# Embedding lookups, pairwise feature dot products and a three-layer top network

A Trainium2 kernel in raw Bass, and a series of changes to it. Each change is traced through the code, then its result is given.

Ten small tables are looked up as one-hot matmuls: each table arrives by DMA in `raw`, the scalar engine writes its rounded part to `hi`, the vector engine writes the remainder to `lo`, and the tensor engine multiplies both by `onehot` slots, or by `onehot_last` for the last chunk. The other 17 tables are gathered into `rows_sb` from the gpsimd queue, transposed through the two `rowsT` banks and split the same way into `embT`. For each of four batch tiles, eight gram steps alternate between the two halves of `gram`; the scalar and vector engines copy the diagonal blocks out, and the vector engine sums, transposes and packs 351 pair products into `feats`, which a three-layer network in `mlp` turns into `y_sb`. The scalar, vector and tensor engines walk one list, `SCHEDULE`, in the same order, and counting semaphores order each hand-over. Tensors made with `sel` serve only the selection phase, and those allocated after `selecting.close()` reuse their bytes.

## The inputs

The reference program's inputs, by name, type and shape:

~~~text
dense_ctx: float32 [512, 16]
ids: int32 [512, 27]
tbl_0: float32 [1250, 128]
tbl_1: float32 [1000, 128]
tbl_2: float32 [12500, 128]
tbl_3: float32 [1250, 128]
tbl_4: float32 [125000, 128]
tbl_5: float32 [1000, 128]
tbl_6: float32 [12500, 128]
tbl_7: float32 [1000, 128]
tbl_8: float32 [1000, 128]
tbl_9: float32 [1250, 128]
tbl_10: float32 [1000, 128]
tbl_11: float32 [12500, 128]
tbl_12: float32 [12500, 128]
tbl_13: float32 [12500, 128]
tbl_14: float32 [12500, 128]
tbl_15: float32 [1250, 128]
tbl_16: float32 [1000, 128]
tbl_17: float32 [1000, 128]
tbl_18: float32 [1250, 128]
tbl_19: float32 [12500, 128]
tbl_20: float32 [12500, 128]
tbl_21: float32 [1250, 128]
tbl_22: float32 [1250, 128]
tbl_23: float32 [1250, 128]
tbl_24: float32 [1250, 128]
tbl_25: float32 [1000, 128]
tbl_26: float32 [1250, 128]
W_top1: float32 [367, 512]
b_top1: float32 [512]
W_top2: float32 [512, 256]
b_top2: float32 [256]
W_top3: float32 [256, 1]
~~~

## The kernel

This version passes the check below.

~~~python
from contextlib import ExitStack
import concourse.bass as bass
import concourse.mybir as mybir
import numpy as np
FP32 = mybir.dt.float32
FP32R = mybir.dt.float32r
INT32 = mybir.dt.int32
ALU = mybir.AluOpType
ACT = mybir.ActivationFunctionType
P = 128
BATCH = 512
DIM = 128
ROWS = [1250, 1000, 12500, 1250, 125000, 1000, 12500, 1000, 1000, 1250, 1000, 12500, 12500, 12500,
        12500, 1250, 1000, 1000, 1250, 12500, 12500, 1250, 1250, 1250, 1250, 1000, 1250]
NF = len(ROWS)
DENSE = 16
H1, H2 = 512, 256
TILES = BATCH // P
CHUNK = 125
SELECTED = sorted(sorted(range(NF), key=lambda f: (ROWS[f], f))[:10], key=lambda f: (ROWS[f], f))
LOOKED_UP = [f for f in range(NF) if f not in SELECTED]
SLOTS = LOOKED_UP + SELECTED
NS, NL = len(SELECTED), len(LOOKED_UP)
CHUNKS = [ROWS[f] // CHUNK for f in SELECTED]
MAX_CHUNKS = max(CHUNKS)
FIRST_CHUNK = [sum(CHUNKS[:k]) for k in range(NS + 1)]
FIRST_ONEHOT = [FIRST_CHUNK[k] - k for k in range(NS + 1)]
CHUNK_OF = [FIRST_CHUNK[k] + c for k in range(NS) for c in range(CHUNKS[k] - 1)]
SIZES = sorted(set(CHUNKS))
PER_BANK = 4
LOOKUP_GROUPS = [list(range(g, min(g + PER_BANK, NL))) for g in range(0, NL, PER_BANK)]
NG = len(LOOKUP_GROUPS)
QUAD = 32
SIDE = P // QUAD
GROUPS = P // SIDE
STEP_GROUPS = 4
STEPS = GROUPS // STEP_GROUPS
HALF_STEPS = STEPS // 2
WIDTH = 4
def pack_plan():
    steps, pairs = [], []
    blocks = range(1, NF, WIDTH)
    for b0 in blocks:
        rows = min(WIDTH, NF - b0)
        steps.append(("rectangle", b0, rows, b0))
        pairs += [(a, b) for b in range(b0, b0 + rows) for a in range(b0)]
    for r in range(1, WIDTH):
        inner = [b0 for b0 in blocks if b0 + r < NF]
        steps.append(("triangles", r, len(inner), r))
        pairs += [(b0 + x, b0 + r) for b0 in inner for x in range(r)]
    return steps, pairs
def pair_views(square, kind, at, count, width):
    if kind == "rectangle":
        ba = square[:, at * QUAD:(at + count) * QUAD].rearrange("p (r x) -> p r x", x=QUAD)
        ab = square[:, 0:width * QUAD].rearrange("p (x r) -> p r x", r=QUAD)
        return ba[:, :, 0:width], ab[:, at:at + count, :]
    diagonal = WIDTH * (QUAD + 1)
    first = (1 + at) * QUAD + 1
    ba = square[:, first:first + diagonal * count].rearrange("p (i y) -> p i y", y=diagonal)
    first = QUAD + 1 + at
    ab = square[:, first:first + diagonal * count].rearrange("p (i y) -> p i y", y=diagonal)
    ab = ab[:, :, 0:WIDTH * QUAD].rearrange("p i (x y) -> p i x y", y=QUAD)
    return ba[:, :, 0:width], ab[:, :, 0:width, 0]
PACKING, PAIRS = pack_plan()
NPAIRS = NF * (NF - 1) // 2
FEATURES = NPAIRS + DENSE
K1 = -(-FEATURES // P)
K2, K3 = H1 // P, H2 // P
WRITTEN = [sum(count * width for *_, count, width in PACKING[:n]) for n in range(len(PACKING) + 1)]
PACKED_BY = [min(n for n, w in enumerate(WRITTEN) if w >= min((k + 1) * P, NPAIRS)) for k in range(K1)]
ROOM = WIDTH * (QUAD + 1) * -(-NF // WIDTH) + 2 * QUAD + 1
WARM_UP = 10
KEEP_BUSY = 4
LATE = 1
SPREAD = {0: [1] * 5 + [0] * 3, 1: [1] * 5 + [0] * 3, 2: [1] * 5 + [0] * 3, 3: [0] * 8}
MLP_AT = {1: {4: ["features"], 5: ["layer1"], 6: ["layer2"], 7: ["layer3"]},
          2: {4: ["features"], 5: ["layer1"], 6: ["layer2"], 7: ["layer3"]},
          3: {-1: ["features", "layer1", "layer2", "layer3"]}}
ACT_QUADS = [2] * 8
ONEHOT_RING = 7
RAW_RING = 3
TABLE_RING = 2
BY_SCALAR = 2
IDS_RING = 3
ROWS_RING = 7
def feature_rows():
    at = []
    for a, b in PAIRS:
        i, j = sorted((SLOTS[a], SLOTS[b]))
        at.append(j * (j - 1) // 2 + i)
    return at + list(range(NPAIRS, FEATURES))
def act_blocks(n):
    return n // STEPS * sum(ACT_QUADS) + sum(ACT_QUADS[:n % STEPS])
def dve_blocks(n):
    return SIDE * n - act_blocks(n)
def schedule():
    lookups = [("transpose", t, g) for t in range(TILES) for g in range(NG)]
    order = []
    def add(*steps):
        for step in steps:
            if step[0] == "gram" and step[2] == 0:
                while lookups and lookups[0][1] <= step[1]:
                    order.append(lookups.pop(0))
            order.append(step)
    def add_lookups():
        order.append(lookups.pop(0))
    for k in range(NS):
        add(("select", k))
        if k >= LATE:
            add_lookups()
    for t in range(TILES):
        during = MLP_AT.get(t, {})
        add(*[(stage, t - 1) for stage in during.get(-1, [])])
        for c in range(STEPS):
            add(("gram", t, c))
            for _ in range(SPREAD[t][c]):
                if lookups and lookups[0][1] <= t + 1:
                    add_lookups()
            add(*[(stage, t - 1) for stage in during.get(c, [])])
    add(*[(stage, TILES - 1) for stage in ("features", "layer1", "layer2", "layer3")])
    return order
SCHEDULE = schedule()
def tower(nc, dense, ids, ids_rows, tables, w1, b1, w2, b2, w3, out):
    with ExitStack() as ctx:
        def sb(name, shape, dt=FP32):
            return ctx.enter_context(nc.sbuf_tensor(name, shape, dt))
        selecting = ExitStack()
        def sel(name, shape, dt=FP32):
            return selecting.enter_context(nc.sbuf_tensor(name, shape, dt))
        def ps(name, shape):
            return ctx.enter_context(nc.psum_tensor(name, shape, FP32))
        def sem(name):
            return ctx.enter_context(nc.semaphore(name))
        ids_sb = sb("ids_sb", [P, TILES, NF], INT32)
        rows_sb = sb("rows_sb", [P, ROWS_RING, PER_BANK, DIM])
        embT = sb("embT", [P, TILES, GROUPS, 2, SIDE, QUAD], FP32R)
        identity = sb("identity", [P, P])
        zero = sb("zero", [P, 1])
        feats = sb("feats", [P, 2, K1 * P])
        y_sb = sb("y_sb", [1, BATCH])
        w3_sb = sb("w3_sb", [P, K3])
        b1_sb = sb("b1_sb", [P, K2])
        b2_sb = sb("b2_sb", [P, K3])
        ids_all = sel("ids_all", [CHUNK, IDS_RING, BATCH], INT32)
        raw = sel("raw", [CHUNK, RAW_RING, MAX_CHUNKS * DIM])
        hi = sel("hi", [CHUNK, TABLE_RING, MAX_CHUNKS * DIM], FP32R)
        lo = sel("lo", [CHUNK, TABLE_RING, MAX_CHUNKS * DIM], FP32R)
        onehot = sel("onehot", [CHUNK, ONEHOT_RING, BATCH], FP32R)
        onehot_last = sel("onehot_last", [CHUNK, 2, BATCH], FP32R)
        number_i = sel("number_i", [CHUNK, 2, MAX_CHUNKS], INT32)
        number = sel("number", [CHUNK, 2, MAX_CHUNKS])
        minus_last = sel("minus_last", [CHUNK, 2])
        selecting.close()
        w1_sb = sb("w1_sb", [P, K1, H1])
        w2_sb = sb("w2_sb", [P, K2, H2])
        blocks = sb("blocks", [P, GROUPS, 2, NF])
        sums = sb("sums", [P, GROUPS, NF])
        square = sb("square", [P, ROOM])
        featsT = sb("featsT", [P, K1 * P])
        h1T = sb("h1T", [P, K2 * P])
        h2T = sb("h2T", [P, K3 * P])
        rowsT = ps("rowsT", [P, 2, BATCH])
        gram = ps("gram", [P, 2, 2, BATCH])
        mlp = ps("mlp", [P, 2, BATCH])
        ids_in = sem("ids_in")
        gathered = [[sem(f"gathered_{t}_{g}") for g in range(NG)] for t in range(TILES)]
        table_in = [sem(f"table_in_{r}") for r in range(RAW_RING)]
        ids_all_in = [sem(f"ids_all_in_{r}") for r in range(IDS_RING)]
        w_in = sem("w_in")
        dense_in = [sem(f"dense_in_{t}") for t in range(2)]
        out_done = sem("out_done")
        setup = sem("setup")
        number_done = sem("number_done")
        low_padded = sem("low_padded")
        pad_done = sem("pad_done")
        hi_done = sem("hi_done")
        lo_done = sem("lo_done")
        negated = sem("negated")
        onehot_done = sem("onehot_done")
        distance_done = sem("distance_done")
        last_done = sem("last_done")
        chunk_used = sem("chunk_used")
        transposed = sem("transposed")
        lookups_read = sem("lookups_read")
        selected_read = sem("selected_read")
        gram_full = sem("gram_full")
        blocks_act = sem("blocks_act")
        blocks_dve = sem("blocks_dve")
        lookups_low = sem("lookups_low")
        summed = sem("summed")
        square_done = sem("square_done")
        packed = sem("packed")
        featsT_full = sem("featsT_full")
        featsT_done = sem("featsT_done")
        l1_full = sem("l1_full")
        h1_done = sem("h1_done")
        l2_full = sem("l2_full")
        h2_done = sem("h2_done")
        l3_full = sem("l3_full")
        y_done = sem("y_done")
        def block_in(n, q):
            rows = gram[q * QUAD:(q + 1) * QUAD, n % 2, :, :].rearrange("p b (g m x) -> p (b g) m x", m=2, x=P)
            return rows[:, :, :, q * QUAD:q * QUAD + NF]
        def block_out(c, q):
            return blocks[q * QUAD:(q + 1) * QUAD, c * STEP_GROUPS:(c + 1) * STEP_GROUPS, :, :]
        block = ctx.enter_context(nc.Block())
        @block.sync
        def _(sp):
            def load_selected(k):
                f, n = SELECTED[k], CHUNKS[k]
                if k >= IDS_RING:
                    sp.wait_ge(onehot_done, FIRST_ONEHOT[k - IDS_RING + 1])
                    sp.wait_ge(distance_done, k - IDS_RING + 1)
                sp.dma_start(ids_all[:, k % IDS_RING, :],
                             ids_rows[f:f + 1, :].broadcast_to([CHUNK, BATCH])).then_inc(ids_all_in[k % IDS_RING], 16)
                if k < BY_SCALAR:
                    return
                if k >= RAW_RING:
                    sp.wait_ge(hi_done, 2 * (k - RAW_RING + 1))
                    sp.wait_ge(lo_done, 2 * (k - RAW_RING + 1))
                sp.dma_start(raw[:, k % RAW_RING, 0:n * DIM],
                             tables[f].rearrange("(p c) d -> p (c d)", c=n)).then_inc(table_in[k % RAW_RING], 16)
            sp.dma_start(ids_sb[:, :, :], ids).then_inc(ids_in, 16)
            load_selected(0)
            load_selected(1)
            load_selected(2)
            for dst, src in ((w3_sb, w3), (b1_sb, b1), (b2_sb, b2)):
                sp.dma_start(dst[:, :], src).then_inc(w_in, 16)
            def load_dense(t):
                if t >= 2:
                    sp.wait_ge(featsT_full, t - 1)
                sp.dma_start(feats[:, t % 2, NPAIRS:FEATURES], dense[t * P:(t + 1) * P, :]).then_inc(dense_in[t % 2], 16)
            load_dense(0)
            load_dense(1)
            for k in range(3, NS):
                load_selected(k)
            sp.wait_ge(chunk_used, FIRST_CHUNK[NS])
            sp.dma_start(w1_sb[:, :, :], w1.rearrange("(k p) n -> p k n", p=P)).then_inc(w_in, 16)
            sp.dma_start(w2_sb[:, :, :], w2.rearrange("(k p) n -> p k n", p=P)).then_inc(w_in, 16)
            load_dense(2)
            load_dense(3)
            sp.wait_ge(y_done, TILES)
            sp.dma_start(out.rearrange("n o -> o n"), y_sb[:, :]).then_inc(out_done, 16)
            sp.wait_ge(out_done, 16)
        @block.gpsimd
        def _(pool):
            for n, chunks in enumerate(SIZES):
                pool.iota(number_i[:, n, 0:chunks], pattern=[[1, chunks]], base=0,
                          channel_multiplier=chunks).then_inc(setup, 1)
            pool.memset(identity[:, :], 0.0).then_inc(setup, 1)
            pool.memset(zero[:, :], 0.0).then_inc(setup, 1)
            constants = len(SIZES) + 2
            pool.wait_ge(setup, constants)
            pool.affine_select(out=identity[:, :], in_=identity[:, :], compare_op=ALU.not_equal, fill=1.0,
                               base=0, pattern=[[-1, P]], channel_multiplier=1).then_inc(setup, 1)
            pool.wait_ge(ids_in, 16)
            for t in range(TILES):
                for g, group in enumerate(LOOKUP_GROUPS):
                    n = t * NG + g
                    if n >= ROWS_RING:
                        pool.wait_ge(transposed, n - ROWS_RING + 1)
                    for x, slot in enumerate(group):
                        f = LOOKED_UP[slot]
                        pool.indirect_dma_start(
                            rows_sb[:, n % ROWS_RING, x, :], None, tables[f],
                            bass.IndirectOffsetOnAxis(ap=ids_sb[:, t, f:f + 1], axis=0),
                        ).then_inc(gathered[t][g], 16)
        SETUP = len(SIZES) + 3
        def halves(width):
            return (0, width // 2), (width // 2, width)
        @block.scalar
        def _(act):
            def split_hi(k):
                n, r = CHUNKS[k], k % TABLE_RING
                act.wait_ge(table_in[k % RAW_RING], 16 * (k // RAW_RING + 1))
                if k >= TABLE_RING:
                    act.wait_ge(chunk_used, FIRST_CHUNK[k - TABLE_RING + 1])
                for first, last in halves(n * DIM):
                    act.activation(hi[:, r, first:last], raw[:, k % RAW_RING, first:last], ACT.Copy).then_inc(hi_done, 1)
            def read_selected(k):
                act.wait_ge(chunk_used, FIRST_CHUNK[k + 1])
                for part in range(2):
                    act.activation(embT[:, :, :, part, :, NL + k].rearrange("p t g s -> p t s g"),
                                   gram[:, k % 2, part, :].rearrange("p (t s g) -> p t s g", t=TILES, s=SIDE),
                                   ACT.Copy).then_inc(selected_read, 1)
            def read_lookups(t, g):
                group = LOOKUP_GROUPS[g]
                act.wait_ge(transposed, t * NG + g + 1)
                act.activation(embT[:, t, :, 0, :, group[0]:group[-1] + 1].rearrange("p g s f -> p f s g"),
                               rowsT[:, (t * NG + g) % 2, 0:len(group) * P].rearrange(
                                   "p (f s g) -> p f s g", s=SIDE, g=GROUPS),
                               ACT.Copy).then_inc(lookups_read, 1)
            for k in range(BY_SCALAR):
                f, n = SELECTED[k], CHUNKS[k]
                act.dma_start(raw[:, k, 0:n * DIM], tables[f].rearrange("(p c) d -> p (c d)", c=n)).then_inc(table_in[k], 16)
            def select_last(k):
                act.wait_ge(ids_all_in[k % IDS_RING], 16 * (k // IDS_RING + 1))
                size = SIZES.index(CHUNKS[k])
                if k >= 2:
                    act.wait_ge(chunk_used, FIRST_CHUNK[k - 1])
                act.activation(onehot_last[:, k % 2, :], ids_all[:, k % IDS_RING, :], ACT.Abs,
                               bias=minus_last[:, size:size + 1]).then_inc(distance_done, 1)
                act.wait_ge(distance_done, k + 1)
                act.activation(onehot_last[:, k % 2, :], onehot_last[:, k % 2, :], ACT.Relu,
                               bias=1.0, scale=-1.0).then_inc(last_done, 1)
            act.wait_ge(setup, SETUP)
            for t in range(TILES):
                pads = embT[:, t, :, 1, :, NF:QUAD]
                act.activation(pads, zero[:, 0:1].unsqueeze(2).unsqueeze(3).broadcast_to([P, GROUPS, SIDE, QUAD - NF]),
                               ACT.Copy).then_inc(low_padded, 1)
            split_hi(0)
            split_hi(1)
            act.wait_ge(number_done, len(SIZES))
            for n, chunks in enumerate(SIZES):
                act.activation(minus_last[:, n:n + 1], number[:, n, chunks - 1:chunks], ACT.Copy,
                               scale=-1.0).then_inc(negated, 1)
            act.wait_ge(negated, len(SIZES))
            select_last(0)
            for step in SCHEDULE:
                if step[0] == "select":
                    if step[1] + 1 < NS:
                        select_last(step[1] + 1)
                    read_selected(step[1])
                    if step[1] + 2 < NS:
                        split_hi(step[1] + 2)
                elif step[0] == "transpose":
                    read_lookups(step[1], step[2])
                elif step[0] == "gram":
                    _, t, c = step
                    n = t * STEPS + c
                    act.wait_ge(gram_full, n + 1)
                    if t and c % HALF_STEPS == 0:
                        act.wait_ge(summed, 2 * (t - 1) + c // HALF_STEPS + 1)
                    for q in range(ACT_QUADS[c]):
                        act.activation(block_out(c, q), block_in(n, q), ACT.Copy).then_inc(blocks_act, 1)
                elif step[0] == "layer1":
                    t = step[1]
                    act.wait_ge(w_in, 16 * 5)
                    if t:
                        act.wait_ge(l2_full, K3 * t)
                    for m in range(K2):
                        if m % 2 == 0:
                            act.wait_ge(l1_full, 2 * t + m // 2 + 1)
                        act.activation(h1T[:, m * P:(m + 1) * P], mlp[:, m // 2, (m % 2) * P:(m % 2 + 1) * P],
                                       ACT.Relu, bias=b1_sb[:, m:m + 1]).then_inc(h1_done, 1)
                elif step[0] == "layer2":
                    t = step[1]
                    if t:
                        act.wait_ge(l3_full, t)
                    for m in range(K3):
                        act.wait_ge(l2_full, K3 * t + m + 1)
                        act.activation(h2T[:, m * P:(m + 1) * P], mlp[:, m, 0:P], ACT.Relu,
                                       bias=b2_sb[:, m:m + 1]).then_inc(h2_done, 1)
        @block.vector
        def _(dve):
            dve.wait_ge(setup, SETUP)
            for n, chunks in enumerate(SIZES):
                dve.tensor_copy(number[:, n, 0:chunks], number_i[:, n, 0:chunks]).then_inc(number_done, 1)
            def split_lo(k):
                n, r = CHUNKS[k], k % TABLE_RING
                for h, (first, last) in enumerate(halves(n * DIM)):
                    dve.wait_ge(hi_done, 2 * k + h + 1)
                    dve.tensor_tensor(lo[:, r, first:last], raw[:, k % RAW_RING, first:last],
                                      hi[:, r, first:last], ALU.subtract).then_inc(lo_done, 1)
            def select(k):
                size = SIZES.index(CHUNKS[k])
                dve.wait_ge(ids_all_in[k % IDS_RING], 16 * (k // IDS_RING + 1))
                for c in range(CHUNKS[k] - 1):
                    n = FIRST_ONEHOT[k] + c
                    if n >= ONEHOT_RING:
                        dve.wait_ge(chunk_used, CHUNK_OF[n - ONEHOT_RING] + 1)
                    dve.tensor_scalar(onehot[:, n % ONEHOT_RING, :], ids_all[:, k % IDS_RING, :],
                                      number[:, size, c:c + 1], None, ALU.is_equal).then_inc(onehot_done, 1)
            dve.wait_ge(number_done, len(SIZES))
            for t in range(TILES):
                dve.memset(embT[:, t, :, 0, :, NF:QUAD].bitcast(FP32), 0.0).then_inc(pad_done, 1)
            dve.memset(feats[:, :, FEATURES:K1 * P], 0.0).then_inc(pad_done, 1)
            for step in SCHEDULE:
                if step[0] == "select":
                    select(step[1])
                    if step[1] == 0:
                        split_lo(0)
                    if step[1] + 1 < NS:
                        split_lo(step[1] + 1)
                elif step[0] == "transpose":
                    _, t, g = step
                    n = t * NG + g
                    slots = slice(LOOKUP_GROUPS[g][0], LOOKUP_GROUPS[g][-1] + 1)
                    dve.wait_ge(lookups_read, n + 1)
                    dve.tensor_tensor(embT[:, t, :, 1, :, slots].rearrange("p g s f -> p f s g"),
                                      rowsT[:, n % 2, 0:len(LOOKUP_GROUPS[g]) * P].rearrange(
                                          "p (f s g) -> p f s g", s=SIDE, g=GROUPS),
                                      embT[:, t, :, 0, :, slots].rearrange("p g s f -> p f s g"),
                                      ALU.subtract).then_inc(lookups_low, 1)
                elif step[0] == "gram":
                    _, t, c = step
                    n = t * STEPS + c
                    dve.wait_ge(gram_full, n + 1)
                    if t and c % HALF_STEPS == 0:
                        dve.wait_ge(summed, 2 * (t - 1) + c // HALF_STEPS + 1)
                    for q in range(ACT_QUADS[c], SIDE):
                        dve.tensor_copy(block_out(c, q), block_in(n, q)).then_inc(blocks_dve, 1)
                    if (c + 1) % HALF_STEPS:
                        continue
                    dve.wait_ge(blocks_act, act_blocks(n + 1))
                    dve.wait_ge(blocks_dve, dve_blocks(n + 1))
                    if t:
                        dve.wait_ge(square_done, t)
                    half = slice((c + 1 - HALF_STEPS) * STEP_GROUPS, (c + 1) * STEP_GROUPS)
                    dve.scalar_tensor_tensor(sums[:, half, :], blocks[:, half, 0, :], 0.5, blocks[:, half, 1, :],
                                             ALU.mult, ALU.add).then_inc(summed, 1)
                    if c < STEPS - 1:
                        continue
                    dve.wait_ge(summed, 2 * (t + 1))
                    if t:
                        dve.wait_ge(packed, len(PACKING) * t)
                    dve.transpose(square[:, 0:NF * QUAD].rearrange("p (j i) -> p j i", i=QUAD),
                                  sums[:, :, :].rearrange("p g j -> p j g")).then_inc(square_done, 1)
                    dve.wait_ge(square_done, t + 1)
                    if t >= 2:
                        dve.wait_ge(featsT_full, t - 1)
                    at = 0
                    for packing in PACKING:
                        count, width = packing[2:]
                        dst = feats[:, t % 2, at:at + count * width].rearrange("p (r x) -> p r x", x=width)
                        ba, ab = pair_views(square, *packing)
                        dve.tensor_tensor(dst, ba, ab, ALU.add).then_inc(packed, 1)
                        at += count * width
                elif step[0] == "features":
                    t = step[1]
                    dve.wait_ge(featsT_full, t + 1)
                    if t:
                        dve.wait_ge(l1_full, 2 * t)
                    dve.tensor_copy(featsT[:, :], mlp[:, 0, 0:K1 * P]).then_inc(featsT_done, 1)
                elif step[0] == "layer3":
                    t = step[1]
                    dve.wait_ge(l3_full, t + 1)
                    dve.tensor_copy(y_sb[:, t * P:(t + 1) * P], mlp[0:1, 0, 0:P]).then_inc(y_done, 1)
        @block.tensor
        def _(pe):
            pe.wait_ge(setup, SETUP)
            def keep_busy(times):
                for _ in range(times):
                    pe.matmul(mlp[:, 1, 0:P], identity[:, :], identity[:, :], start=True, stop=True)
            keep_busy(WARM_UP)
            for step in SCHEDULE:
                kind, t = step[0], step[1]
                if kind == "select":
                    k = t
                    r = k % TABLE_RING
                    n = CHUNKS[k]
                    if k >= 2:
                        pe.wait_ge(selected_read, 2 * (k - 1))
                    def moving(c):
                        if c == n - 1:
                            pe.wait_ge(last_done, k + 1)
                            return onehot_last[:, k % 2, :]
                        q = FIRST_ONEHOT[k] + c
                        pe.wait_ge(onehot_done, q + 1)
                        return onehot[:, q % ONEHOT_RING, :]
                    def product(part, c, ones):
                        pe.wait_ge((hi_done, lo_done)[part], 2 * k + 1 + c // (n // 2))
                        return pe.matmul(gram[:, k % 2, part, :], (hi, lo)[part][:, r, c * DIM:(c + 1) * DIM],
                                         ones, start=(c == 0), stop=(c == n - 1))
                    if k == 0:
                        for c in range(n):
                            product(0, c, moving(c))
                        for c in range(n):
                            product(1, c, moving(c)).then_inc(chunk_used, 1)
                        continue
                    for c in range(n):
                        ones = moving(c)
                        product(0, c, ones)
                        product(1, c, ones).then_inc(chunk_used, 1)
                elif kind == "transpose":
                    g = step[2]
                    pe.wait_ge(gathered[t][g], 16 * len(LOOKUP_GROUPS[g]))
                    n = t * NG + g
                    if n >= 2:
                        pe.wait_ge(lookups_read, n - 1)
                        pe.wait_ge(lookups_low, n - 1)
                    for x in range(len(LOOKUP_GROUPS[g])):
                        last = pe.transpose(rowsT[:, n % 2, x * P:(x + 1) * P], rows_sb[:, n % ROWS_RING, x, :], identity[:, :])
                    last.then_inc(transposed, 1)
                elif kind == "gram":
                    c = step[2]
                    n = t * STEPS + c
                    if c == 0:
                        pe.wait_ge(pad_done, TILES + 1)
                        pe.wait_ge(low_padded, TILES)
                        pe.wait_ge(selected_read, 2 * NS)
                        pe.wait_ge(lookups_read, NG * (t + 1))
                        pe.wait_ge(lookups_low, NG * (t + 1))
                    if n >= 2:
                        pe.wait_ge(blocks_act, act_blocks(n - 1))
                        pe.wait_ge(blocks_dve, dve_blocks(n - 1))
                    for g in range(STEP_GROUPS):
                        both = embT[:, t, c * STEP_GROUPS + g].rearrange("p m s f -> p (m s f)")
                        last = pe.matmul(gram[:, n % 2, g // 2, (g % 2) * 2 * P:(g % 2 + 1) * 2 * P],
                                         both[:, 0:P], both, start=True, stop=True)
                    last.then_inc(gram_full, 1)
                elif kind == "features":
                    if t:
                        pe.wait_ge(y_done, t)
                    for k in range(K1):
                        if k == K1 - 1:
                            pe.wait_ge(dense_in[t % 2], 16 * (t // 2 + 1))
                        pe.wait_ge(packed, len(PACKING) * t + PACKED_BY[k])
                        last = pe.transpose(mlp[:, 0, k * P:(k + 1) * P], feats[:, t % 2, k * P:(k + 1) * P], identity[:, :])
                    last.then_inc(featsT_full, 1)
                    if t == TILES - 1:
                        keep_busy(KEEP_BUSY)
                elif kind == "layer1":
                    pe.wait_ge(w_in, 16 * 5)
                    pe.wait_ge(featsT_done, t + 1)
                    for m in range(K2):
                        for k in range(K1):
                            last = pe.matmul(mlp[:, m // 2, (m % 2) * P:(m % 2 + 1) * P], w1_sb[:, k, m * P:(m + 1) * P],
                                             featsT[:, k * P:(k + 1) * P], start=(k == 0), stop=(k == K1 - 1))
                        if m % 2:
                            last.then_inc(l1_full, 1)
                elif kind == "layer2":
                    for m in range(K3):
                        for k in range(K2):
                            pe.wait_ge(h1_done, K2 * t + max(k + 1, 2))
                            last = pe.matmul(mlp[:, m, 0:P], w2_sb[:, k, m * P:(m + 1) * P],
                                             h1T[:, k * P:(k + 1) * P], start=(k == 0), stop=(k == K2 - 1))
                        last.then_inc(l2_full, 1)
                elif kind == "layer3":
                    for k in range(K3):
                        pe.wait_ge(h2_done, K3 * t + k + 1)
                        last = pe.matmul(mlp[0:1, 0, 0:P], w3_sb[:, k:k + 1], h2T[:, k * P:(k + 1) * P],
                                         start=(k == 0), stop=(k == K3 - 1))
                    last.then_inc(l3_full, 1)
def kernel(**inputs):
    import concourse.bacc as bacc
    from concourse.bass_utils import run_bass_kernel_spmd
    def columns(v):
        return np.ascontiguousarray(np.asarray(v).reshape(-1, P).T)
    w1 = np.asarray(inputs["W_top1"])
    w1_rows = np.zeros((K1 * P, H1), w1.dtype)
    w1_rows[:FEATURES] = w1[feature_rows()]
    ids = np.ascontiguousarray(inputs["ids"])
    arrays = {
        "in_dense": np.ascontiguousarray(inputs["dense_ctx"]),
        "in_ids": np.ascontiguousarray(ids.reshape(TILES, P, NF).transpose(1, 0, 2)),
        "in_ids_rows": np.ascontiguousarray(ids.T),
        **{f"in_tbl_{f}": np.ascontiguousarray(inputs[f"tbl_{f}"]) for f in range(NF)},
        "in_w1": w1_rows,
        "in_b1": columns(inputs["b_top1"]),
        "in_w2": np.ascontiguousarray(inputs["W_top2"]),
        "in_b2": columns(inputs["b_top2"]),
        "in_w3": columns(inputs["W_top3"]),
    }
    nc = bacc.Bacc("TRN2", target_bir_lowering=False, num_devices=1)
    dram = {name: nc.dram_tensor(name, a.shape, mybir.dt.from_np(a.dtype), kind="ExternalInput").ap()
            for name, a in arrays.items()}
    y = nc.dram_tensor("out_y", (BATCH, 1), FP32, kind="ExternalOutput").ap()
    tower(nc, dram["in_dense"], dram["in_ids"], dram["in_ids_rows"], [dram[f"in_tbl_{f}"] for f in range(NF)],
          dram["in_w1"], dram["in_b1"], dram["in_w2"], dram["in_b2"], dram["in_w3"], y)
    return run_bass_kernel_spmd(nc, [arrays], core_ids=[0]).results[0]["out_y"]
~~~

## The check

Each version is built for the chip and then run in the instruction-level simulator with its race detector on. The run must end, and the outputs must be finite and agree with the reference within bounds. A version can fail by a data race (a PSUM bank conflict among them), a semaphore race, a deadlock, NaN or inf, wrong values, a read of memory that it has not written, or a refusal by the build. The simulator fills memory that was never written with NaN and refuses most reads of bytes that still belong to an earlier tile.

## Change 1, to the kernel above

~~~diff
--- before.py
+++ after.py
@@ -77,7 +77,7 @@
           2: {4: ["features"], 5: ["layer1"], 6: ["layer2"], 7: ["layer3"]},
           3: {-1: ["features", "layer1", "layer2", "layer3"]}}
 ACT_QUADS = [2] * 8
-ONEHOT_RING = 7
+ONEHOT_RING = 10
 RAW_RING = 3
 TABLE_RING = 2
 BY_SCALAR = 2
~~~

The change raises `ONEHOT_RING` from 7 to 10, so `onehot` holds three more slots of `BATCH` values in the `selecting` region. Two things are to be checked: whether the buffers allocated up to `selecting.close()` fit together in an SBUF partition, and whether the `chunk_used` wait in `select`, indexed by `CHUNK_OF[n - ONEHOT_RING]`, covers the last read of each slot before it is rewritten.

Per partition, the tensors ahead of `onehot` take these bytes: `ids_sb` 432, `rows_sb` 14,336, `embT` 131,072, `identity` 512, `zero` 4, `feats` 3,072, `y_sb` 2,048, `w3_sb` with the biases 32, `ids_all` 6,144, `raw` 15,360, and `hi` and `lo` 10,240 each. The sum is 193,492. The Trainium skill's SBUF page gives a partition 224 KiB, of which 16 KiB is descriptor scratch. That leaves about 212,800 bytes for tensors, so at most about 19,300 remain. Ten slots of 512 four-byte values need 20,480. `onehot` does not fit, and everything counted is still held, because `selecting.close()` comes later.

The ring itself is ordered. One-hot n goes to slot n % 10, last owned by one-hot n - 10. Its wait, `CHUNK_OF[n - ONEHOT_RING] + 1`, names that owner's chunk, and `chunk_used` is raised by the chunk's `product(1, ...)`, the second and last matmul that reads the slot. The build stops earlier, at the allocation of `onehot`.

Verdict: the build refuses it.

Result: the version was refused by the build.

~~~text
AssertionError: ran out of SBUF while allocating tensor onehot (dt.float32r[125, 10, 512]); need 20480B, have 19232B (base=210112, top=229344)
  line 559, in kernel: tower(nc, dram["in_dense"], dram["in_ids"], dram["in_ids_rows"], [dram[f"in_tbl_{f}"] for f in range(NF)],
  line 148, in tower: onehot = sel("onehot", [CHUNK, ONEHOT_RING, BATCH], FP32R)
  line 129, in sel: return selecting.enter_context(nc.sbuf_tensor(name, shape, dt))
~~~

## Change 2, to the kernel above

~~~diff
--- before.py
+++ after.py
@@ -82,7 +82,9 @@
 TABLE_RING = 2
 BY_SCALAR = 2
 IDS_RING = 3
-ROWS_RING = 7
+ROWS_RING = 6
+STAGES = {"F": ("features", 0, 1), "a": ("layer1", 0, 1), "b": ("layer1", 1, 1), "c": ("layer2", 0, 1),
+          "d": ("layer2", 1, 1), "y": ("layer3", 0, 1), "z": ("layer3", 0, 2)}
 def feature_rows():
     at = []
     for a, b in PAIRS:
~~~

The change lowers `ROWS_RING` from 7 to 6 and adds a `STAGES` dictionary with split layer entries. Two things are to be checked: whether the gather's `transposed` wait for `n - ROWS_RING + 1` still covers the last read of the `rows_sb` slot it overwrites, and whether `schedule` and the engine blocks emit and handle the same steps with `STAGES` defined.

Gather n fills `rows_sb[:, n % ROWS_RING, x, :]`, now slot n % 6, whose former owner is group n - 6. For n >= 6 the gpsimd block awaits `transposed` of n - 5. The tensor engine raises `transposed` once per group, on the group's last transpose, in the order n = 0 to 19, and its matmuls complete in program order. The count n - 5 therefore says that group n - 6 has been read in full. Transpose n awaits only gather n on its own semaphore `gathered[t][g]` and older `lookups_read` and `lookups_low` counts, so gather n leans on a transpose six groups back and no circle arises. The tensor shrinks by 2,048 bytes per partition.

`schedule` builds its list from `LATE`, `SPREAD` and `MLP_AT`, and emits whole stages such as ("layer1", t - 1). The engine blocks unpack these: `t = step[1]` in "layer1" on the scalar engine, and `for m in range(K2)` covers both halves there and on the tensor engine. `STAGES` is bound beside them as a plain dictionary that no line reads, so emitted and handled steps agree.

Verdict: it passes the check.

Result: the version passed the check.

## Change 3, to the kernel above

~~~diff
--- before.py
+++ after.py
@@ -82,7 +82,9 @@
 TABLE_RING = 2
 BY_SCALAR = 2
 IDS_RING = 3
-ROWS_RING = 7
+ROWS_RING = 6
+STAGES = {"P": ("pack", 1), "F": ("features", 1), "1": ("layer1", 1), "2": ("layer2", 1), "3": ("layer3", 1),
+          "o": ("layer3", 2)}
 def feature_rows():
     at = []
     for a, b in PAIRS:
~~~

The change shortens `rows_sb` to six slots through `ROWS_RING` and defines a `STAGES` dictionary that names, among others, a "pack" stage. Two things are to be checked: whether every step in `SCHEDULE` still has a handler on each engine that must act on it, and whether each indirect DMA into `rows_sb` waits on `transposed` until its slot has been read.

`schedule` reads `LATE`, `SPREAD` and `MLP_AT`, and yields 10 "select", 20 "transpose", 32 "gram" and 16 network steps. "select", "transpose" and "gram" have branches on the scalar, vector and tensor engines. "features" and "layer3" have them on the tensor and vector engines, "layer1" and "layer2" on the tensor and scalar engines. The work that the dictionary calls "pack" sits in the vector engine's gram branch: past `if c < STEPS - 1:`, step c = 7 transposes `sums` and raises `packed` for every entry of `PACKING`. The tensor engine's "features" wait on `packed` is thus fed by an emitted step.

With six slots, group n reuses the slot of group n - 6. The indirect DMAs from n = 6 on await `transposed` of n - 6 + 1, and that count is raised by the last `pe.transpose` of group n - 6, after which all its reads are finished. The first six groups find fresh slots. Transpose n awaits `gathered[t][g]` of 16 per table in its own group, so the chain runs backward through n and always ends.

Verdict: it passes the check.

Result: the version passed the check.

## Change 4, on top of change 3

~~~diff
--- before.py
+++ after.py
@@ -72,13 +72,15 @@
 WARM_UP = 10
 KEEP_BUSY = 4
 LATE = 1
-SPREAD = {0: [1] * 5 + [0] * 3, 1: [1] * 5 + [0] * 3, 2: [1] * 5 + [0] * 3, 3: [0] * 8}
-MLP_AT = {1: {4: ["features"], 5: ["layer1"], 6: ["layer2"], 7: ["layer3"]},
-          2: {4: ["features"], 5: ["layer1"], 6: ["layer2"], 7: ["layer3"]},
-          3: {-1: ["features", "layer1", "layer2", "layer3"]}}
+LOW_LATE = 2
+AFTER = {0: ["", "L", "", "L", "", "L", "", "L"],
+         1: ["L", "P", "L", "", "L", "F", "1", "2"],
+         2: ["oL", "P", "L", "", "L", "F", "1", "2"],
+         3: ["", "", "", "", "", "", "", ""]}
+BEFORE = {3: "oPLLF1L23"}
 ACT_QUADS = [2] * 8
-ONEHOT_RING = 7
-RAW_RING = 3
+ONEHOT_RING = 11
+RAW_RING = 2
 TABLE_RING = 2
 BY_SCALAR = 2
 IDS_RING = 3
@@ -96,30 +98,40 @@
 def dve_blocks(n):
     return SIDE * n - act_blocks(n)
 def schedule():
-    lookups = [("transpose", t, g) for t in range(TILES) for g in range(NG)]
+    lookups = [(t, g) for t in range(TILES) for g in range(NG)]
+    high_only = []
     order = []
-    def add(*steps):
-        for step in steps:
-            if step[0] == "gram" and step[2] == 0:
-                while lookups and lookups[0][1] <= step[1]:
-                    order.append(lookups.pop(0))
-            order.append(step)
-    def add_lookups():
-        order.append(lookups.pop(0))
+    def transpose():
+        high_only.append(lookups.pop(0))
+        order.append(("transpose", *high_only[-1]))
+    def low_parts(leave=0):
+        while len(high_only) > leave:
+            order.append(("low", *high_only.pop(0)))
     for k in range(NS):
-        add(("select", k))
+        order.append(("select", k))
+        low_parts(LOW_LATE - 1)
         if k >= LATE:
-            add_lookups()
+            transpose()
+    def follow(plan, t):
+        for letter in plan:
+            if letter == "L":
+                if lookups and lookups[0][0] <= t + 1:
+                    low_parts(1)
+                    transpose()
+            else:
+                stage, back = STAGES[letter]
+                order.append((stage, t - back))
     for t in range(TILES):
-        during = MLP_AT.get(t, {})
-        add(*[(stage, t - 1) for stage in during.get(-1, [])])
+        follow(BEFORE.get(t, ""), t)
+        while lookups and lookups[0][0] <= t:
+            low_parts(1)
+            transpose()
+        low_parts()
         for c in range(STEPS):
-            add(("gram", t, c))
-            for _ in range(SPREAD[t][c]):
-                if lookups and lookups[0][1] <= t + 1:
-                    add_lookups()
-            add(*[(stage, t - 1) for stage in during.get(c, [])])
-    add(*[(stage, TILES - 1) for stage in ("features", "layer1", "layer2", "layer3")])
+            order.append(("gram", t, c))
+            low_parts()
+            follow(AFTER[t][c], t)
+    follow("PF123", TILES)
     return order
 SCHEDULE = schedule()
 def tower(nc, dense, ids, ids_rows, tables, w1, b1, w2, b2, w3, out):
@@ -139,7 +151,6 @@
         identity = sb("identity", [P, P])
         zero = sb("zero", [P, 1])
         feats = sb("feats", [P, 2, K1 * P])
-        y_sb = sb("y_sb", [1, BATCH])
         w3_sb = sb("w3_sb", [P, K3])
         b1_sb = sb("b1_sb", [P, K2])
         b2_sb = sb("b2_sb", [P, K3])
@@ -161,6 +172,7 @@
         featsT = sb("featsT", [P, K1 * P])
         h1T = sb("h1T", [P, K2 * P])
         h2T = sb("h2T", [P, K3 * P])
+        y_sb = sb("y_sb", [1, BATCH])
         rowsT = ps("rowsT", [P, 2, BATCH])
         gram = ps("gram", [P, 2, 2, BATCH])
         mlp = ps("mlp", [P, 2, BATCH])
@@ -225,7 +237,6 @@
             sp.dma_start(ids_sb[:, :, :], ids).then_inc(ids_in, 16)
             load_selected(0)
             load_selected(1)
-            load_selected(2)
             for dst, src in ((w3_sb, w3), (b1_sb, b1), (b2_sb, b2)):
                 sp.dma_start(dst[:, :], src).then_inc(w_in, 16)
             def load_dense(t):
@@ -234,7 +245,7 @@
                 sp.dma_start(feats[:, t % 2, NPAIRS:FEATURES], dense[t * P:(t + 1) * P, :]).then_inc(dense_in[t % 2], 16)
             load_dense(0)
             load_dense(1)
-            for k in range(3, NS):
+            for k in range(2, NS):
                 load_selected(k)
             sp.wait_ge(chunk_used, FIRST_CHUNK[NS])
             sp.dma_start(w1_sb[:, :, :], w1.rearrange("(k p) n -> p k n", p=P)).then_inc(w_in, 16)
@@ -384,7 +395,7 @@
                         split_lo(0)
                     if step[1] + 1 < NS:
                         split_lo(step[1] + 1)
-                elif step[0] == "transpose":
+                elif step[0] == "low":
                     _, t, g = step
                     n = t * NG + g
                     slots = slice(LOOKUP_GROUPS[g][0], LOOKUP_GROUPS[g][-1] + 1)
@@ -411,8 +422,8 @@
                     half = slice((c + 1 - HALF_STEPS) * STEP_GROUPS, (c + 1) * STEP_GROUPS)
                     dve.scalar_tensor_tensor(sums[:, half, :], blocks[:, half, 0, :], 0.5, blocks[:, half, 1, :],
                                              ALU.mult, ALU.add).then_inc(summed, 1)
-                    if c < STEPS - 1:
-                        continue
+                elif step[0] == "pack":
+                    t = step[1]
                     dve.wait_ge(summed, 2 * (t + 1))
                     if t:
                         dve.wait_ge(packed, len(PACKING) * t)
~~~

The change rewrites `schedule` with separate "low" and "pack" steps, resizes `onehot` and `raw`, moves `y_sb` after `selecting.close()`, and starts the later `load_selected` loop at 2. Two things are to be checked: whether every `rowsT` bank has its `lookups_low` count before reuse without a circular wait, and whether each `raw` slot is refilled only after `hi_done` and `lo_done` cover its readers.

Every `transpose()` is preceded by `low_parts` with one entry left, so ("low", n - 2) stands ahead of ("transpose", n). The tensor engine's wait on `lookups_low` of n - 1 counts lows 0 to n - 2. Low n awaits `lookups_read` of n + 1, raised in the scalar engine's transpose n, which awaits the tensor engine's transpose n. All three engines walk the list in one order and each wait points backward, so no circle forms. `low_parts()` before gram (t, 0) brings the total to 9, 10, 15 and 20, against 5(t + 1) awaited. Pack t also stands before gram (t + 1, 3), whose `sums` write awaits `square_done`.

Tables 0 and 1 come from the scalar queue and `range(2, NS)` loads 2 to 9 once each, so `table_in[k % 2]` reaches 16 * (k // 2 + 1) with table k. Each refill awaits `hi_done` and `lo_done` of 2(k - 1), both halves of tables 0 to k - 2, the last being the slot's former owner. `split_hi(k - 2)` and `split_lo(k - 2)` wait for no table after k - 2, so the refill closes no circle. Against the first kernel, which fits, `rows_sb`, `raw` and `y_sb` free 2,048, 5,120 and 2,048 bytes for the 8,192 that four more `onehot` slots take. `y_sb`, now over bytes of `lo`, is first written in layer3 of tile 0, behind every selection matmul.

Verdict: it passes the check.

Result: the version passed the check.

## Change 5, on top of change 4

~~~diff
--- before.py
+++ after.py
@@ -237,6 +237,7 @@
             sp.dma_start(ids_sb[:, :, :], ids).then_inc(ids_in, 16)
             load_selected(0)
             load_selected(1)
+            load_selected(2)
             for dst, src in ((w3_sb, w3), (b1_sb, b1), (b2_sb, b2)):
                 sp.dma_start(dst[:, :], src).then_inc(w_in, 16)
             def load_dense(t):
~~~

The change adds a `load_selected(2)` call before the weight loads, while the later loop still runs over `range(2, NS)`. Two things are to be checked: whether the counts awaited on `ids_all_in` and `table_in` each stand for the transfer that the waiting reader needs, and whether every write into an `ids_all` or `raw` slot is ordered after the earlier reads of that slot.

`ids_all_in[2]` serves k = 2, 5 and 8 with awaited counts 16, 32 and 48. Two runs for k = 2 raise it to 32, which is what `select(5)` and `select_last(5)` await, so those pass without the ids of k = 5. `table_in[0]` goes to 16 with table 0, then 32 and 48 with table 2 twice, and 48 is what `split_hi(4)` awaits for table 4. The counts no longer name their transfers.

For k = 2 the test `if k >= IDS_RING:` is false, so both calls issue the DMA into `ids_all[:, 2, :]` with no wait. Between them the sync queue awaits `hi_done` and `lo_done`, which say nothing of `ids_all_in[2]`. The Trainium skill's DMA page states that two DMAs on one queue and engine are not ordered in their writes, and that only the completion semaphore orders them. The two writes into slot 2 of `ids_all` therefore race. Both carry the same row, so this pair alone would not harm a chip, but the early counts could. The second write is met first, since it is issued before `load_selected(4)`.

Verdict: it fails with a data race.

Result: the version failed with a data race.

~~~text
RaceCondition: Single-core race (core 0)
WRITE(ids_all) without proper synchronization with prior op WRITE(ids_all) that updates ids_all_in_2 to 16, but this WRITE only waited on ids_all_in_2 >= 0. Both are SDMA packets (numbered per (queue, engine) ring, over the whole run, in the order their producers registered them): prior is packets on HWDGE queue of SP (qSPDynamicHW) engines 0,1,2,3,4 (#3 on engine 0); current is packets on HWDGE queue of SP (qSPDynamicHW) engines 0,1,2,3,4 (#10 on engine 0): same ring (engine 0), but no packet from #3 up to (not including) #10 carries DMB or WB, and a bit on the later packet itself orders noth [cut]
[cut]
~~~

## Change 6, to the kernel above

~~~diff
--- before.py
+++ after.py
@@ -382,7 +382,7 @@
                         split_lo(0)
                     if step[1] + 1 < NS:
                         split_lo(step[1] + 1)
-                elif step[0] == "transpose":
+                elif step[0] == "low":
                     _, t, g = step
                     n = t * NG + g
                     slots = slice(LOOKUP_GROUPS[g][0], LOOKUP_GROUPS[g][-1] + 1)
~~~

The change makes the vector block's lookup-subtraction branch match step kind "low" instead of "transpose". Two things are to be checked: whether `SCHEDULE` yields a "low" step for every lookup group `(t, g)`, and whether `lookups_low` reaches the counts that the tensor engine awaits before reusing `rowsT` and before the first gram step of each tile.

`schedule` fills `lookups` with ("transpose", t, g) for four tiles and five groups, and pops these 20 tuples into `order`. Its other kinds are "select", "gram" and the four network stages. The vector branch that ends in `.then_inc(lookups_low, 1)` now tests for "low", a kind that the list never holds, so the vector engine passes over each "transpose" entry and `lookups_low` stays at 0.

The list begins select 0, select 1, transpose 0, select 2, transpose 1, select 3, transpose 2. Transposes 0 and 1 take fresh `rowsT` banks. At n = 2 the tensor engine awaits `lookups_read` and `lookups_low` of n - 1 = 1, and the second stays at 0. It stops after 32 chunks. The scalar engine then stops in `read_lookups` for n = 2, awaiting `transposed` of 3. The gpsimd block stops at n = 9, awaiting 9 - 7 + 1 = 3. The vector engine reaches one-hot 35, the first of select 5, and awaits `chunk_used` of `CHUNK_OF[28] + 1` = 33, which belongs to the tensor engine's select 4. Each is held by the tensor engine, whose own count nobody raises.

Verdict: it deadlocks.

Result: the version deadlocked.

~~~text
DeadlockException: Deadlock detected!
simulate(): machine quiescent with 23 timeline(s) still parked — deadlock:
  core 0 I-1269: parked on DeviceAcquire { device: Engine { engine: PE, component: WAIT_STAGE }, role: OTHER, parts: DeviceParts { mask: 65535, mode: 0 } }
  core 0 I-1269: parked on SemWait { wait: SyncWait { sync_type: semaphore, id: 148, ant_name: Some("lookups_low"), wait_mode: sem_ge_imm, wait_value: Some(1), wait_reg: None }, receive_overhead_ns: 29 }
  core 0 I-1270: parked on DeviceAcquire { device: Engine { engine: PE, component: WAIT_STAGE }, role: OTHER, parts: DeviceParts { mask: 65535, mode: 0 } }
  core 0 I-1271: parked on DeviceAcquire { device: Engine { engine: PE, component: WAIT_STAGE }, role: OTHER, parts: DeviceParts { mask: 65535, mode: 0 } }
[cut]
~~~

## Change 7, on top of change 4

~~~diff
--- before.py
+++ after.py
@@ -151,6 +151,7 @@
         identity = sb("identity", [P, P])
         zero = sb("zero", [P, 1])
         feats = sb("feats", [P, 2, K1 * P])
+        y_sb = sb("y_sb", [1, BATCH])
         w3_sb = sb("w3_sb", [P, K3])
         b1_sb = sb("b1_sb", [P, K2])
         b2_sb = sb("b2_sb", [P, K3])
~~~

The change adds a `y_sb` allocation ahead of the `selecting` buffers, keeping the existing one after `selecting.close()`. Two things are to be checked: whether two `sb("y_sb", ...)` calls leave the vector block's writes and the output DMA on one valid tensor, and whether everything live before `selecting.close()` fits in an SBUF partition with the added bytes.

Python binds `y_sb` at the first call, before the engine blocks use the name. The first tensor takes 2,048 bytes per partition. The second call stands after `selecting.close()`, below every `sel` allocation, so those must succeed first.

Ahead of `onehot_last` a partition holds `ids_sb` 432, `rows_sb` 12,288, `embT` 131,072, `identity` 512, `zero` 4, `feats` 3,072, `y_sb` 2,048, `w3_sb` with the biases 32, `ids_all` 6,144, `raw`, `hi` and `lo` 10,240 each, and `onehot` 22,528, in all 208,852 bytes. Padding the five small tensors to 32 bytes adds 108, giving 208,960. The Trainium skill's SBUF page leaves 224 - 16 KiB, about 212,800 bytes, so about 3,840 remain and `onehot_last` needs 2 x 512 x 4 = 4,096. On this count it is about 250 bytes short. Even unpadded, `number_i`, `number` and `minus_last` would carry the sum to 213,116. The build stops at `onehot_last`, before the second `y_sb`.

Verdict: the build refuses it.

Result: the version was refused by the build.

~~~text
AssertionError: ran out of SBUF while allocating tensor onehot_last (dt.float32r[125, 2, 512]); need 4096B, have 3872B (base=225472, top=229344)
  line 573, in kernel: tower(nc, dram["in_dense"], dram["in_ids"], dram["in_ids_rows"], [dram[f"in_tbl_{f}"] for f in range(NF)],
  line 163, in tower: onehot_last = sel("onehot_last", [CHUNK, 2, BATCH], FP32R)
  line 143, in sel: return selecting.enter_context(nc.sbuf_tensor(name, shape, dt))
~~~
